# A change to a kernel

A Trainium2 kernel in raw Bass. Each change is traced through the code before it is run; then its result is given, and at the end why.

## The inputs

From the reference program:

~~~python
kernel_name = 'mk_flamingo_gated_d1_seqx_r2_1afa08'
~~~

The reference program's inputs, by name, type and shape:

~~~text
x: float32 [4, 2048, 512]
ctx_1024: float32 [4, 77, 512]
g_xattn: float32 [1]
g_ffn: float32 [1]
L0_xattn_ln_gamma: float32 [512]
L0_xattn_ln_beta: float32 [512]
L0_xattn_w_q: float32 [512, 1024]
L0_xattn_w_kv: float32 [512, 2048]
L0_xattn_w_out: float32 [1024, 512]
L0_xattn_b_out: float32 [512]
L0_xattn_gate: float32 [1]
L0_ffn_gate_w: float32 [10, 512]
L0_ffn_gate_b: float32 [10]
L0_ffn_expert_w: float32 [8, 512, 512]
L0_ffn_expert_b: float32 [8, 512]
~~~

## The kernel

This version passes the check below. Parts that the changes do not touch are left out, as marked.

~~~python
from contextlib import ExitStack
import concourse.bass as bass
from concourse import mybir
from concourse.alu_op_type import AluOpType as ALU
F32 = mybir.dt.float32
F16 = mybir.dt.float16
I32 = mybir.dt.int32
U32 = mybir.dt.uint32
ACT = mybir.ActivationFunctionType
AX_X = mybir.AxisListType.X
P = 128
D = 512
DT = D // P
HEADS = 16
DH = 64
INNER = HEADS * DH
PAIRS = INNER // P
BATCH = 4
SEQ = 2048
KEYS = 77
TOKENS = BATCH * SEQ
TILES = TOKENS // P
TPB = SEQ // P
COLS = HEADS * KEYS
KT = -(-COLS // P)
LAST = COLS - (KT - 1) * P
ROOM = P - LAST
LAST_LO = LAST + (LAST - ROOM)
# ... lines 29 to 32 left out
EXPERTS = 8
GATES = EXPERTS + 2
TOP_K = 2
# ... lines 36 to 39 left out
TABLE_ROWS = TABLE_TILES * P
# ... lines 41 to 43 left out
RANK0 = 2 * GROUP * GATES
RING = 5
PASSES = -(-(TILES + EXPERTS) // RING)
LIST = PASSES * RING
NO_TOKEN = float(TOKENS)
M_SCALE = 64.0
U_SCALE = 64.0
P_SCALE = 4096.0
G_SCALE = 64.0
W_SCALE = 64.0
PRODUCTS = ((0, 0), (0, 1), (1, 0))
# ... lines 55 to 60 stand in the diff
    whole = min(k1, KT - 1)
    yield engine.dma_start(u_sb[:, k0:whole], u[k0 * P:whole * P].rearrange("(k p) l n -> p k l n", p=P))
    if k1 == KT:
        first = (KT - 1) * P
        yield engine.dma_start(u_sb[0:LAST, KT - 1], u[first:COLS, 0:1].broadcast_to([LAST, 2, D]))
        yield engine.dma_start(u_sb[LAST:P, KT - 1, 0], u[first:first + ROOM, 1])
        yield engine.dma_start(u_sb[LAST:LAST_LO, KT - 1, 1], u[first + ROOM:COLS, 1])
class Rows:
    def __init__(self, stack, nc):
        def sb(name, shape, dt=F32):
            return stack.enter_context(nc.sbuf_tensor(name, shape, dt))
        def sem(name):
            return stack.enter_context(nc.semaphore(name))
# ... lines 74 to 80 stand in the diff
        self.rstd = sb("rstd", [P, 2, 1])
        self.minus_half = sb("minus_half", [P, 1])
        self.z = sb("z", [P, 2, D])
        self.z_parts = sb("z_parts", [P, 2, 2, D], F16)
        self.zT = sb("zT", [P, 2, 2, DT, P], F16)
        self.gate_parts = sb("gate_parts", [P, DT, 2, GATES], F16)
        self.gates = sb("gates", [P, 3])
        self.tanhs = sb("tanhs", [P, 3])
        self.ffn_gain = sb("ffn_gain", [P, 1])
        self.affine_in = sem("affine_in")
        self.half_ready = sem("half_ready")
        self.x_ln_in = [sem(f"x_ln_in{s}") for s in range(2)]
        self.stats_ready = sem("stats_ready")
        self.moments_ready = sem("moments_ready")
        self.spread_ready = sem("spread_ready")
        self.rstd_ready = sem("rstd_ready")
        self.z_ready = sem("z_ready")
        self.affine_done = sem("affine_done")
# ... lines 99 to 154 stand in the diff
        wout_in = [sem(f"wout_in{i}") for i in range(WOUT_CHUNKS)]
        small_in = sem("small_in")
        gate_rows_in = sem("gate_rows_in")
        tanh_ready = sem("tanh_ready")
        gain_ready = sem("gain_ready")
# ... lines 160 to 167 stand in the diff
        product_ready = sem("product_ready")
        hi_ready = sem("hi_ready")
        lo_ready = sem("lo_ready")
# ... lines 171 to 253 stand in the diff
            sp.dma_start(row.beta[:], ln_beta.rearrange("(a d) -> a d", a=1).broadcast_to([P, D])).then_inc(
                row.affine_in, 16)
            for i in range(2):
# ... lines 257 to 264 stand in the diff
                        sp.dma_start(row.x_ln[:, i, :], x_in[(i + 2) * P:(i + 3) * P, :]).then_inc(row.x_ln_in[i], 16)
                if n == TURNED:
                    sp.wait_ge(row.z_hi_ready, 1)
                    sp.wait_ge(row.z_lo_ready, 1)
                    sp.dma_start_transpose(out=row.zT[:, 0].rearrange("p l t q -> p (l t) q"),
                                           in_=row.z_parts[:, 0].rearrange("p l d -> p (l d)")).then_inc(row.zT_in[0], 16)
                if staged(n) is not None:
                    for piece, to in u_pieces(n):
                        sp.dma_start(to, piece).then_inc(u_stored[staged(n) % US], 16)
            sp.wait_ge(u_stored[0], u_stores(0, 0))
            sp.wait_ge(table_clear, 16)
        @block.tensor
        def _(pe):
            def bank(n):
                if n >= NB:
# ... lines 280 to 380 stand in the diff
        def _(dve):
            def measure(i, s):
                dve.wait_ge(row.x_ln_in[s], 16 * (i // 2) + 16)
                dve.bn_stats(row.stats[:, s], row.x_ln[:, s, :]).then_inc(row.stats_ready, 1)
                dve.wait_ge(row.stats_ready, i + 1)
                dve.bn_aggr(row.moments[:, s], row.stats[:, s]).then_inc(row.moments_ready, 1)
# ... lines 387 to 440 stand in the diff
                                   ALU.subtract).then_inc(wout_lo_ready, 1)
            pool.wait_ge(row.half_ready, 1)
            for i in range(2):
                pool.wait_ge(row.spread_ready, i + 1)
                pool.tensor_tensor(row.rstd[:, i], row.spread[:, i], row.minus_half[:], ALU.pow).then_inc(row.rstd_ready, 1)
            for i in range(2):
                pool.wait_ge(row.z_hi_ready, i + 1)
                pool.tensor_tensor(row.z_parts[:, i, 1, :], row.z[:, i, :], row.z_parts[:, i, 0, :],
                                   ALU.subtract).then_inc(row.z_lo_ready, 1)
            pool.wait_ge(row.spread_ready, 3)
            pool.tensor_tensor(row.rstd[:, 0], row.spread[:, 0], row.minus_half[:], ALU.pow).then_inc(row.rstd_ready, 1)
def attend(nc, ident, ident16, x_in, u_dram, m_all, u_sb, comb, gate_b,
           ln, table, placed, ones16, expert_w, w_parts, listing, expert_b, expert_bias, bias_in):
    with ExitStack() as stack:
        def sb(name, shape, dt=F32):
            return stack.enter_context(nc.sbuf_tensor(name, shape, dt))
        def psum(name, shape, dt=F32):
            return stack.enter_context(nc.psum_tensor(name, shape, dt))
        def sem(name):
            return stack.enter_context(nc.semaphore(name))
        w_raw = sb("w_raw", [P, 2, D // 2])
        gamma, beta, x_ln, z, z_parts, zT = ln.gamma, ln.beta, ln.x_ln, ln.z, ln.z_parts, ln.zT
        stats, moments, spread, rstd, minus_half = ln.stats, ln.moments, ln.spread, ln.rstd, ln.minus_half
        gate_parts, ffn_gain = ln.gate_parts, ln.ffn_gain
# ... lines 465 to 497 left out
        region = sb("region", [P, TOP_K, EXPERTS])
# ... lines 499 to 501 left out
        mine = sb("mine", [P, GROUP * TOP_K, EXPERTS])
        row = sb("row", [P, GROUP * TOP_K])
# ... lines 504 to 525 left out
        stats_ready, moments_ready, spread_ready, rstd_ready = (
            ln.stats_ready, ln.moments_ready, ln.spread_ready, ln.rstd_ready)
        z_ready, affine_done, z_hi_ready, z_lo_ready = ln.z_ready, ln.affine_done, ln.z_hi_ready, ln.z_lo_ready
# ... lines 529 to 600 left out
        block = stack.enter_context(nc.Block())
# ... lines 602 to 1283 left out
class Listing:
    def __init__(self, stack, nc):
        def sb(name, shape, dt=F32):
            return stack.enter_context(nc.sbuf_tensor(name, shape, dt))
# ... lines 1288 to 1319 left out
        last, n = self.tiles_f, 1
        for to in self.ends:
# ... lines 1322 to 1341 left out
class Choice:
    def __init__(self, stack, nc, k, x_got, sum_got, yT_banks, out_banks):
        def sem(name):
            return stack.enter_context(nc.semaphore(f"{name}_{k}"))
        def sb(name, shape, dt):
            return stack.enter_context(nc.sbuf_tensor(f"{name}_{k}", shape, dt))
# ... lines 1348 to 1362 left out
def run_experts(nc, ident, ones16, w_parts, slots, expert_bias, bias_in, got_rings, comb, x_final, table, listing):
    R = RING
    EARLY = 4
    LEAD = 4
    TURNS = 3
    with ExitStack() as stack:
        def sb(name, shape, dt=F32):
            return stack.enter_context(nc.sbuf_tensor(name, shape, dt))
# ... lines 1371 to 1409 left out
        def run(engine, c, step, lead, uses_experts=False):
# ... lines 1411 to 1426 left out
        block = stack.enter_context(nc.Block())
        @block.sync
        def _(sp):
            spots = table.rearrange("(p t) w -> p t w", p=P)
            def fetch(k, r, places, signals):
                for s, (place, signal) in enumerate(zip(places, signals)):
                    sp.dma_start(slots[:, k, r * R + s, :],
                                 spots[:, bass.ds(place, 1), :].rearrange("p a w -> p (a w)")).then_inc(signal, 16)
            def places(k, r):
                row = listing.tile_at[0:1, k, r * R:(r + 1) * R]
                return nc.values_load_multi_w_load_instructions(row, (sp.engine,), min_val=0, max_val=TABLE_TILES - 1,
                                                                skip_runtime_bounds_check_because="find_tiles clamps it")[1]
            sp.wait_ge(listing.listed, 1)
            first = places(0, 0)
            sp.wait_ge(listing.scattered[0], 16 * TOP_K * (TILES - 2 * GROUP))
            sp.wait_ge(listing.scattered[1], 16 * 2 * GROUP)
            fetch(0, 0, first, FIRST * entry_in[0:1] + (R - FIRST) * entry_in[1:2])
            for r in range(1, PASSES):
                sp.wait_ge(entry_in[0], 16 * (FIRST + R * (r - 1)))
                fetch(0, r, places(0, r), R * entry_in[0:1])
                if r == 1:
                    sp.wait_ge(listing.listed, 2)
                    sp.wait_ge(listing.scattered[2], 16 * 2 * GROUP)
                sp.wait_ge(entry_in[1], 16 * (R - FIRST + R * (r - 1)))
                fetch(1, r - 1, places(1, r - 1), R * entry_in[1:2])
            sp.wait_ge(entry_in[1], 16 * (R - FIRST + R * (PASSES - 1)))
            fetch(1, PASSES - 1, places(1, PASSES - 1), R * entry_in[1:2])
            sp.wait_ge(entry_in[0], 16 * (FIRST + R * (PASSES - 1)))
            sp.wait_ge(entry_in[1], 16 * (R - FIRST + R * PASSES))
# ... lines 1456 to 1539 left out
        def _(act):
# ... lines 1541 to 1545 left out
            def normalize(c, r, s, j):
# ... lines 1547 to 1551 left out
                act.activation(y[:, buffer(s), :], c.x_got[:, s, :], ACT.Identity, bias=own[:, 0:1],
                               scale=own[:, 1:2]).then_inc(c.y_ready, 1)
# ... lines 1554 to 1556 left out
            for c in choices:
                def step(r, s, live, _):
# ... lines 1559 to 1570 left out
        def _(dve):
# ... lines 1572 to 1598 left out
            def name_out(c, r, s, j, first_tiles):
# ... lines 1600 to 1606 left out
                if c.k == 0:
                    dve.tensor_scalar(c.token_out[:, s, :], own, 2.0, 1.0, ALU.mult, ALU.add).then_inc(
# ... lines 1609 to 1611 left out
            def finish(c, r, s, j):
# ... lines 1613 to 1616 left out
                dve.scalar_tensor_tensor(result[:, s, :], c.out_bank[buffer(s)][:], own, biased[:, buffer(s), :],
                                         ALU.mult, ALU.add).then_inc(c.result_ready, 1)
# ... lines 1619 to 1624 left out
            for c in choices:
                def step(r, s, live, pass_experts):
# ... lines 1627 to 1644 left out
                tiles = run(dve, c, step, R, uses_experts=True)
def flamingo_block(nc, x, ctx_1024, g_xattn, g_ffn, L0_xattn_ln_gamma, L0_xattn_ln_beta, L0_xattn_w_q,
                   L0_xattn_w_kv, L0_xattn_w_out, L0_xattn_b_out, L0_xattn_gate, L0_ffn_gate_w, L0_ffn_gate_b,
                   L0_ffn_expert_w, L0_ffn_expert_b, identity, out):
    x_in = x.rearrange("b s d -> (b s) d")
    x_final = out.rearrange("b s d -> (b s) d")
    u_dram = nc.dram_tensor("u_dram", [BATCH, COLS, 2, D], F16, kind="Internal").ap()
    comb = nc.dram_tensor("comb", [TOKENS, 2 * D], F32, kind="Internal").ap()
    table = nc.dram_tensor("table", [TABLE_ROWS, 4], F32, kind="Internal").ap()
    with ExitStack() as stack:
        ident = stack.enter_context(nc.sbuf_tensor("ident", [P, P], F32))
# ... lines 1656 to 1679 stand in the diff
        bias_in = stack.enter_context(nc.semaphore("bias_in"))
        expert_bias = u_sb[:].rearrange("p k l n -> p (k l n)")[:, 0:2 * EXPERTS * D].bitcast(F32).rearrange(
            "p (e n) -> p e n", e=EXPERTS)
        attend(nc, ident, ident16, x_in, u_dram, m_all, u_sb, comb,
               L0_ffn_gate_b, row, table, placed, ones16, L0_ffn_expert_w, w_parts, listing, L0_ffn_expert_b, expert_bias,
               bias_in)
        slots = stack.enter_context(nc.sbuf_tensor("slots", [P, TOP_K, LIST, 4], F32))
        got_rings = [stack.enter_context(nc.sbuf_tensor("one_ring", [P, RING, D], F32)),
                     stack.enter_context(nc.sbuf_tensor("two_ring", [P, RING, 2, D], F32))]
        run_experts(nc, ident, ones16, w_parts, slots, expert_bias, bias_in, got_rings, comb, x_final, table, listing)
_INS = ['x', 'ctx_1024', 'g_xattn', 'g_ffn', 'L0_xattn_ln_gamma', 'L0_xattn_ln_beta', 'L0_xattn_w_q',
# ... lines 1691 to 1708 left out
~~~

## The check

Each version is built for the chip and then run in the instruction-level simulator with its race detector on. The run must end, and the outputs must be finite and agree with the reference within bounds. A version can fail by a data race, a semaphore race, a deadlock, NaN or inf, wrong values, a read of memory that it has not written, or a refusal by the build. The simulator fills memory that was never written with NaN and refuses most reads of bytes that still belong to an earlier tile. The race detector takes semaphore waits and drains, with what follows from them, as order. Queue order serves between TensorE's matmuls and transposes, except in the row-tile case below; on another engine it does not order a compute instruction's write after an earlier compute instruction's read, whatever the distance. It also counts as data races, when nothing orders them, two engines on one PSUM bank and 32-partition quadrant, reads included; two matmuls from different row tiles of one tiling mode into one bank and quadrant; and two Pool instructions in which different Q7 cores both read or both write the same 16 partitions, the cores being counted from each operand's start partition. A wait on an engine's compute instruction covers its earlier compute instructions. Most reads of SBUF or PSUM bytes last written under another tensor's name are refused, padding included.

## Change 1, to the kernel above

~~~diff
--- before.py
+++ after.py
@@ -55,6 +55,7 @@
 REGION = DT * 2 * COLS
 REGIONS = BATCH + 1
 W_STEP = COLS
+FOLD_SLOTS = 4
 def load_u(engine, u_sb, u_dram, b, g):
     u = u_dram[bass.ds(b, 1)].rearrange("a r l n -> (a r) l n")
     k0, k1 = PT_GROUPS[g]
@@ -74,7 +75,7 @@
         self.gamma = sb("gamma", [P, D])
         self.beta = sb("beta", [P, D])
         self.x_ln = sb("x_ln", [P, 2, D])
-        self.u_stored = [sem(f"u_stored{i}") for i in range(8)]
+        self.u_stored = [sem(f"u_stored{i}") for i in range(FOLD_SLOTS)]
         self.stats = sb("stats", [P, 2, 6])
         self.moments = sb("moments", [P, 2, 2])
         self.spread = sb("spread", [P, 2, 1])
@@ -99,56 +100,70 @@
         self.z_hi_ready = sem("z_hi_ready")
         self.z_lo_ready = sem("z_lo_ready")
         self.zT_in = [sem(f"zT_in{s}") for s in range(2)]
-def fold_context(nc, ident, wq, wkv, wout, b_out, gate, g_xattn, ctx, arena, m_all, u_dram, u_sb, table,
-                 x_in, ln_gamma, ln_beta, gate_w, g_ffn, row):
-    NB = 8
-    US = 8
+def fold_context(nc, ident, identity, ident16, ones16, wq, wkv, wout, b_out, gate, g_xattn, ctx, arena, m_all, u_dram,
+                 u_sb, table, x_in, ln_gamma, ln_beta, gate_w, g_ffn, row):
+    NB = 4
+    US = FOLD_SLOTS
     FILL = 66
     FILLS = TABLE_TILES // FILL
-    MEASURED, NORMALIZED, SPLIT, TURNED, THIRD = 4, 10, 18, 26, 30
-    C_SCALE, W16, K_SCALE = 16.0, 64.0, 16.0
+    MEASURED, NORMALIZED, SPLIT, TURNED, THIRD = 2, 5, 9, 13, 15
+    C_SCALE, W16, V_SCALE = 16.0, 64.0, 16.0
+    K_SCALE, WQ_SCALE = 2.0, M_SCALE * DH ** -0.5 / 2.0
     KV_CHUNKS, WQ_CHUNKS, WOUT_CHUNKS = 4, 2, 2
     PER_CHUNK = PAIRS // WOUT_CHUNKS
     PAIR_KEYS = 2 * KEYS
-    G0 = DT
-    K0 = G0 + 1
-    V0 = K0 + PAIRS
-    WQ0 = V0 + PAIRS
-    M0 = WQ0 + PAIRS
-    NM = DT * HEADS
-    U0 = M0 + NM
-    NU = BATCH * KT
+    TWOS = PAIRS // 2
+    KD = KT // 2
+    NU = BATCH * KD
     CK = BATCH * KEYS
     HALVES = (slice(0, DH), slice(DH, P))
+    SEQ = [("ctx", n) for n in range(DT // 2)] + [("k", n) for n in range(TWOS)] + [("gates", 0)]
+    SEQ += [("wq", n) for n in range(TWOS)]
+    for n in range(TWOS):
+        SEQ += [("v", n)] + [("m", 4 * n + k) for k in range(4)]
+    for n in range(NU):
+        SEQ += [("u", n)]
+        if n % KD < 4:
+            SEQ += [("m", 4 * TWOS + n - n // KD)]
+    AT = {job: n for n, job in enumerate(SEQ)}
     with ExitStack() as stack:
         def sb(name, shape, dt=F32):
             return stack.enter_context(nc.sbuf_tensor(name, shape, dt))
         def sem(name):
             return stack.enter_context(nc.semaphore(name))
         CHUNK = 2 * DT * D
+        def chunk_at(region, half):
+            a = region * REGION + half * (REGION // 2)
+            return arena[:, a:a + CHUNK]
+        def as_raw(chunk):
+            return chunk.bitcast(F32).rearrange("p (t n) -> p t n", t=DT)
+        def as_parts(chunk):
+            return chunk.rearrange("p (l t n) -> p l t n", l=2, t=DT)
         k_parts = arena[:, 0:2 * PAIRS * CK].rearrange("p (l m c) -> p l m c", l=2, m=PAIRS)
-        at = [2 * PAIRS * CK] + [REGION + n * CHUNK for n in range(KV_CHUNKS - 1 + WQ_CHUNKS)]
-        raws = [arena[:, a:a + CHUNK].bitcast(F32).rearrange("p (t n) -> p t n", t=DT) for a in at]
-        raw_kv, raw_wq = raws[:KV_CHUNKS], raws[KV_CHUNKS:]
-        at = REGION + (KV_CHUNKS - 1 + WQ_CHUNKS) * CHUNK
-        kvw_parts = arena[:, at:at + KV_CHUNKS * CHUNK].rearrange("p (c l t n) -> p c l t n", c=KV_CHUNKS, l=2, t=DT)
-        at += KV_CHUNKS * CHUNK
+        raw_kv = [as_raw(chunk_at(0, 1)), as_raw(chunk_at(1, 0))] * 2
+        raw_wq = [as_raw(chunk_at(2, 0)), as_raw(chunk_at(3, 0))]
+        kvw_parts = [as_parts(chunk_at(*where)) for where in ((4, 0), (4, 1), (1, 1), (2, 1))]
+        at = 3 * REGION + REGION // 2
         ctxT = arena[:, at:at + 2 * DT * CK].rearrange("p (l t c) -> p l t c", l=2, t=DT)
+        at = REGION // 2 + CHUNK
+        fill = arena[:, at:at + 2 * FILL * 4].bitcast(F32).rearrange("p (r w) -> p r w", w=4)
+        ones_row = arena[0:1, at + 2 * FILL * 4:at + 2 * FILL * 4 + KEYS]
         lent = u_sb[:].rearrange("p k l n -> p (k l n)")
         ctx_sb = lent[0:KEYS, 0:2 * BATCH * D].bitcast(F32).rearrange("p (b d) -> p b d", b=BATCH)
-        gate_rows = lent[0:GATES, 2 * BATCH * D:2 * (BATCH + 1) * D].bitcast(F32)
         raw_wout = lent[:, 0:2 * PAIRS * D].bitcast(F32).rearrange("p (m n) -> p m n", m=PAIRS)
-        v_block = sb("v_block", [P, 2, BATCH, COLS], F16)
+        at = 2 * PAIRS * D
+        bias = lent[0:1, at:at + 2 * D].bitcast(F32)
+        gate_rows = lent[0:GATES, at + 2 * D:at + 4 * D].bitcast(F32)
+        v_block = sb("v_block", [P, 2, BATCH, KT * P], F16)
         wout_parts = sb("wout_parts", [P, PAIRS, 2, D], F16)
+        u_stage = sb("u_stage", [P, US, 2, 2, D], F16)
         wq_parts = sb("wq_parts", [P, 2, PAIRS, D], F16)
-        u_stage = wq_parts[:].rearrange("p l m n -> p (l m n)").rearrange("p (u l n) -> p u l n", u=US, l=2)
-        fill = sb("fill", [P, FILL, 4])
-        bias = sb("bias", [1, D])
         bias_parts = sb("bias_parts", [1, 2, D], F16)
-        ones_row = sb("ones_row", [1, KEYS], F16)
         gates, tanhs = row.gates, row.tanhs
         u_gain = sb("u_gain", [P, 1])
-        banks = [stack.enter_context(nc.psum_tensor(f"fold{i}", [P, 512], F32)) for i in range(NB)]
+        tanh_half = sb("tanh_half", [P, 1])
+        banks = [stack.enter_context(nc.psum_tensor(f"fold{i}", [P, 2, 512], F32)) for i in range(NB)]
+        ident_in = sem("ident_in")
         ctx_in = sem("ctx_in")
         kv_in = [sem(f"kv_in{i}") for i in range(KV_CHUNKS)]
         wq_in = [sem(f"wq_in{i}") for i in range(WQ_CHUNKS)]
@@ -160,8 +175,9 @@
         ones_ready = sem("ones_ready")
         bias_hi_ready = sem("bias_hi_ready")
         bias_lo_ready = sem("bias_lo_ready")
-        chunk_hi_ready = sem("chunk_hi_ready")
-        chunk_lo_ready = sem("chunk_lo_ready")
+        kvw_hi_ready = sem("kvw_hi_ready")
+        kvw_lo_ready = sem("kvw_lo_ready")
+        wout_hi_ready = sem("wout_hi_ready")
         wout_scaled = sem("wout_scaled")
         wout_lo_ready = sem("wout_lo_ready")
         v_clear = sem("v_clear")
@@ -171,83 +187,80 @@
         u_stored = row.u_stored
         fill_ready = sem("fill_ready")
         table_clear = sem("table_clear")
-        def by_head(to, part, m, a):
-            h = 2 * m + a
-            return to[HALVES[a], part, :, h * KEYS:(h + 1) * KEYS]
-        def u_job(n):
-            b, k = divmod(n, KT)
-            return b, k, P if k < KT - 1 else LAST
         def staged(n):
-            b, k, _ = u_job(n)
+            b, j = divmod(n, KD)
             if b == 0:
-                return 0 if k == KT - 1 else None
-            return n - KT + 1
-        def job(n):
-            bank = banks[n % NB]
-            if n == G0:
-                return [(row.gate_parts[:, :, 0, :], row.gate_parts[:, :, 1, :], row.gate_parts[:, :, 0, :],
-                         bank[:, 0:DT * GATES].rearrange("p (t g) -> p t g", t=DT), G_SCALE)]
-            if n < K0:
-                return [(ctxT[:, 0, n], ctxT[:, 1, n], ctxT[:, 0, n], bank[:, 0:CK], C_SCALE)]
-            if n < V0:
-                m = n - K0
-                return [(k_parts[:, 0, m], k_parts[:, 1, m], k_parts[:, 0, m], bank[:, 0:CK], K_SCALE / (C_SCALE * W16))]
-            if n < WQ0:
-                m = n - V0
-                return [(by_head(v_block, 0, m, a), by_head(v_block, 1, m, a), by_head(v_block, 0, m, a),
-                         bank[HALVES[a], 0:CK].rearrange("p (b j) -> p b j", b=BATCH), K_SCALE / (C_SCALE * W16))
-                        for a in range(2)]
-            if n < M0:
-                m = n - WQ0
-                return [(wq_parts[:, 0, m], wq_parts[:, 1, m], wq_parts[:, 0, m], bank[:], W16)]
-            if n < U0:
-                t, h = divmod(n - M0, HEADS)
-                cols = slice(h * KEYS, (h + 1) * KEYS)
-                hi = m_all[:, :, t, 0, cols]
-                return [(hi, m_all[:, :, t, 1, cols], hi, bank[:, 0:CK].rearrange("p (b j) -> p b j", b=BATCH),
-                         M_SCALE * DH ** -0.5 / (K_SCALE * W16))]
-            _, k, rows = u_job(n - U0)
-            q = staged(n - U0)
-            to = u_sb[:, k] if q is None else u_stage[0:rows, q % US]
-            return [(to[:, 0], to[:, 1], to[:, 0], bank[0:rows, :], u_gain[0:rows, :])]
+                return 0 if j == KD - 1 else None
+            return n - KD + 1
+        def head_of(to, h):
+            return to[:, :, h * KEYS:(h + 1) * KEYS]
+        def job(what, n):
+            bank = banks[AT[what, n] % NB]
+            keys = bank[:, :, 0:CK]
+            two = slice(2 * n, 2 * n + 2)
+            if what == "ctx":
+                return [(ctxT[:, 0, two], ctxT[:, 1, two], keys, C_SCALE)]
+            if what == "k":
+                return [(k_parts[:, 0, two], k_parts[:, 1, two], keys, K_SCALE / (C_SCALE * W16))]
+            if what == "gates":
+                return [(row.gate_parts[:, :, 0, :], row.gate_parts[:, :, 1, :],
+                         bank[:, 0, 0:DT * GATES].rearrange("p (t g) -> p t g", t=DT), G_SCALE)]
+            if what == "wq":
+                return [(wq_parts[:, 0, two], wq_parts[:, 1, two], bank[:], WQ_SCALE)]
+            if what == "v":
+                return [(head_of(v_block[half, 0], 4 * n + 2 * k + a), head_of(v_block[half, 1], 4 * n + 2 * k + a),
+                         bank[half, k, 0:CK].rearrange("p (b j) -> p b j", b=BATCH), V_SCALE / (C_SCALE * W16))
+                        for k in range(2) for a, half in enumerate(HALVES)]
+            if what == "m":
+                t, m = divmod(n, PAIRS)
+                hi, lo = (m_all[:, :, t, part, m * PAIR_KEYS:(m + 1) * PAIR_KEYS].rearrange("p b (a j) -> p a b j", a=2)
+                          for part in range(2))
+                return [(hi, lo, keys.rearrange("p a (b j) -> p a b j", b=BATCH), 1.0)]
+            q = staged(n)
+            to = u_sb[:, two] if q is None else u_stage[:, q % US]
+            return [(to[:, :, 0], to[:, :, 1], bank[:], u_gain[:])]
         def u_pieces(n):
-            b, k, rows = u_job(n)
+            b, j = divmod(n, KD)
+            k = 2 * j
             stage = u_stage[:, staged(n) % US]
+            if b > 0 and j < KD - 1:
+                return [(stage, u_dram[b, k * P:(k + 2) * P].rearrange("(k p) l n -> p k l n", p=P))]
             if b > 0:
-                return [(stage[0:rows], u_dram[b, k * P:k * P + rows])]
-            return [(stage[0:LAST, 0:1].broadcast_to([LAST, 2, D]), u_sb[0:LAST, k]),
-                    (stage[0:ROOM, 1], u_sb[LAST:P, k, 0]),
-                    (stage[ROOM:LAST, 1], u_sb[LAST:LAST_LO, k, 1])]
+                return [(stage[:, 0], u_dram[b, k * P:(k + 1) * P]), (stage[0:LAST, 1], u_dram[b, (k + 1) * P:COLS])]
+            return [(stage[:, 0], u_sb[:, k]),
+                    (stage[0:LAST, 1, 0:1].broadcast_to([LAST, 2, D]), u_sb[0:LAST, k + 1]),
+                    (stage[0:ROOM, 1, 1], u_sb[LAST:P, k + 1, 0]),
+                    (stage[ROOM:LAST, 1, 1], u_sb[LAST:LAST_LO, k + 1, 1])]
         def u_stores(slot, last):
             return 16 * sum(len(u_pieces(n)) for n in range(NU) if staged(n) in range(slot, last + 1, US))
-        def stage_free(engine, n):
-            q = staged(n - U0) if n >= U0 else None
-            if q is not None and q >= US:
-                engine.wait_ge(u_stored[q % US], u_stores(q % US, q - US))
         row.u_stores = [u_stores(s, NU) for s in range(US)]
         block = stack.enter_context(nc.Block())
         @block.sync
         def _(sp):
             def load_columns(to, src, c, signal):
                 sp.dma_start(to, src[:, c * D:(c + 1) * D].rearrange("(t p) n -> p t n", p=P)).then_inc(signal, 16)
+            sp.dma_start(ident[:], identity).then_inc(ident_in, 16)
             sp.dma_start(ctx_sb[:], ctx.rearrange("b j d -> j b d")).then_inc(ctx_in, 16)
+            for c in range(2):
+                load_columns(raw_kv[c], wkv, c, kv_in[c])
+            for c in range(WQ_CHUNKS):
+                load_columns(raw_wq[c], wq, c, wq_in[c])
+            sp.dma_start(gate_rows[:], gate_w).then_inc(gate_rows_in, 16)
+            for c in range(2, KV_CHUNKS):
+                sp.wait_ge(kvw_lo_ready, 2 * (c - 1))
+                load_columns(raw_kv[c], wkv, c, kv_in[c])
             sp.dma_start(gates[:, 0:1], gate.rearrange("(a b) -> a b", a=1).broadcast_to([P, 1])).then_inc(small_in, 16)
             sp.dma_start(gates[:, 1:2], g_xattn.rearrange("(a b) -> a b", a=1).broadcast_to([P, 1])).then_inc(small_in, 16)
             sp.dma_start(gates[:, 2:3], g_ffn.rearrange("(a b) -> a b", a=1).broadcast_to([P, 1])).then_inc(small_in, 16)
             sp.dma_start(bias[:], b_out.rearrange("(a d) -> a d", a=1)).then_inc(small_in, 16)
-            sp.dma_start(gate_rows[:], gate_w).then_inc(gate_rows_in, 16)
-            for c in range(KV_CHUNKS):
-                load_columns(raw_kv[c], wkv, c, kv_in[c])
-            for c in range(WQ_CHUNKS):
-                load_columns(raw_wq[c], wq, c, wq_in[c])
-            sp.wait_ge(product_ready, K0)
+            sp.wait_ge(product_ready, AT["ctx", DT // 2 - 1] + 1)
             for c in range(WOUT_CHUNKS):
                 sp.dma_start(raw_wout[:, c * PER_CHUNK:(c + 1) * PER_CHUNK],
                              wout[c * PER_CHUNK * P:(c + 1) * PER_CHUNK * P, :].rearrange("(m p) n -> p m n", p=P)).then_inc(
                                  wout_in[c], 16)
             sp.wait_ge(fill_ready, 2)
             sp.dma_start(table.rearrange("(p c r) w -> p c (r w)", p=P, c=FILLS),
-                         fill[:].rearrange("p r w -> p (r w)").unsqueeze(1).broadcast_to([P, FILLS, FILL * 4]),
+                         fill.rearrange("p r w -> p (r w)").unsqueeze(1).broadcast_to([P, FILLS, FILL * 4]),
                          ).then_inc(table_clear, 16)
             sp.dma_start(row.gamma[:], ln_gamma.rearrange("(a d) -> a d", a=1).broadcast_to([P, D])).then_inc(
                 row.affine_in, 16)
@@ -257,8 +270,8 @@
                 sp.dma_start(row.x_ln[:, i, :], x_in[i * P:(i + 1) * P, :]).then_inc(row.x_ln_in[i], 16)
             for n in range(NU):
                 if staged(n) is not None:
-                    sp.wait_ge(hi_ready, U0 + n + 1)
-                    sp.wait_ge(lo_ready, U0 + n + 1)
+                    sp.wait_ge(hi_ready, AT["u", n] + 1)
+                    sp.wait_ge(lo_ready, AT["u", n] + 1)
                 if n == NORMALIZED:
                     for i in range(2):
                         sp.wait_ge(row.z_ready, i + 1)
@@ -280,101 +293,132 @@
                     pe.wait_ge(hi_ready, n - NB + 1)
                     pe.wait_ge(lo_ready, n - NB + 1)
                 return banks[n % NB]
-            pe.wait_ge(ctx_in, 16)
-            for t in range(DT):
-                out = bank(t)
-                for b in range(BATCH):
-                    last = pe.transpose(out[:, b * KEYS:(b + 1) * KEYS], ctx_sb[:, b, t * P:(t + 1) * P],
-                                        ident[0:KEYS, 0:KEYS])
-                last.then_inc(product_ready, 1)
-            out = bank(G0)
-            pe.wait_ge(gate_rows_in, 16)
-            for t in range(DT):
-                last = pe.transpose(out[:, t * GATES:(t + 1) * GATES], gate_rows[:, t * P:(t + 1) * P],
-                                    ident[0:GATES, 0:GATES])
-            last.then_inc(product_ready, 1)
-            pe.wait_ge(hi_ready, DT)
-            pe.wait_ge(lo_ready, DT)
-            for m in range(2 * PAIRS):
-                out = bank(K0 + m)
+            def turn_ctx(n, out):
+                for t in range(2):
+                    for b in range(BATCH):
+                        last = pe.transpose(out[:, t, b * KEYS:(b + 1) * KEYS],
+                                            ctx_sb[:, b, (2 * n + t) * P:(2 * n + t + 1) * P], ident[0:KEYS, 0:KEYS])
+                return last
+            def project(m, out):
                 c, col = divmod(m * P, D)
-                pe.wait_ge(chunk_hi_ready, c + 1)
-                pe.wait_ge(chunk_lo_ready, c + 1)
+                for h in range(2):
+                    pe.wait_ge(kvw_hi_ready, 2 * c + h + 1)
+                    pe.wait_ge(kvw_lo_ready, 2 * c + h + 1)
+                    for k in range(2):
+                        for t in range(2 * h, 2 * h + 2):
+                            for wp, cp in PRODUCTS:
+                                last = pe.matmul(out[:, k, 0:CK], kvw_parts[c][:, wp, t, col + k * P:col + (k + 1) * P],
+                                                 ctxT[:, cp, t, :], start=(t == 0 and (wp, cp) == PRODUCTS[0]),
+                                                 stop=(t == DT - 1 and (wp, cp) == PRODUCTS[-1]))
+                return last
+            def turn_gates(out):
+                pe.wait_ge(gate_rows_in, 16)
                 for t in range(DT):
-                    for wp, cp in PRODUCTS:
-                        last = pe.matmul(out[:, 0:CK], kvw_parts[:, c, wp, t, col:col + P], ctxT[:, cp, t, :],
-                                         start=(t == 0 and (wp, cp) == PRODUCTS[0]),
-                                         stop=(t == DT - 1 and (wp, cp) == PRODUCTS[-1]))
-                last.then_inc(product_ready, 1)
-            for m in range(PAIRS):
-                out = bank(WQ0 + m)
-                c, col = divmod(m * P, D)
+                    last = pe.transpose(out[:, 0, t * GATES:(t + 1) * GATES], gate_rows[:, t * P:(t + 1) * P],
+                                        ident[0:GATES, 0:GATES])
+                return last
+            def turn_wq(n, out):
+                c, col = divmod(2 * n * P, D)
                 pe.wait_ge(wq_in[c], 16)
-                for t in range(DT):
-                    last = pe.transpose(out[:, t * P:(t + 1) * P], raw_wq[c][:, t, col:col + P], ident[:])
-                last.then_inc(product_ready, 1)
-            pe.wait_ge(hi_ready, M0)
-            pe.wait_ge(lo_ready, M0)
-            for n in range(0, NM, 2):
-                t, h = divmod(n, HEADS)
-                m = h // 2
-                outs = [bank(M0 + n), bank(M0 + n + 1)]
+                for k in range(2):
+                    for t in range(DT):
+                        last = pe.transpose(out[:, k, t * P:(t + 1) * P], raw_wq[c][:, t, col + k * P:col + (k + 1) * P],
+                                            ident[:])
+                return last
+            def multiply_m(n, out):
+                t, m = divmod(n, PAIRS)
                 for wp, kp in PRODUCTS:
                     for a, half in enumerate(HALVES):
-                        last = pe.matmul(outs[a][:, 0:CK], wq_parts[half, wp, m, t * P:(t + 1) * P], k_parts[half, kp, m, :],
+                        last = pe.matmul(out[:, a, 0:CK], wq_parts[half, wp, m, t * P:(t + 1) * P], k_parts[half, kp, m, :],
                                          start=((wp, kp) == PRODUCTS[0]), stop=((wp, kp) == PRODUCTS[-1]))
-                        if (wp, kp) == PRODUCTS[-1]:
-                            last.then_inc(product_ready, 1)
-            pe.wait_ge(ones_ready, 1)
-            pe.wait_ge(bias_lo_ready, 1)
-            for n in range(NU):
-                b, k, rows = u_job(n)
-                if b == 0:
-                    c = (k * P + rows - 1) // PAIR_KEYS // PER_CHUNK
-                    pe.wait_ge(chunk_hi_ready, KV_CHUNKS + c + 1)
-                    pe.wait_ge(wout_lo_ready, c + 1)
-                out = bank(U0 + n)
-                for m in range((k * P + rows - 1) // PAIR_KEYS, k * P // PAIR_KEYS - 1, -1):
-                    mine = min(rows, (m + 1) * PAIR_KEYS - k * P)
-                    for vp, wp in PRODUCTS:
-                        last = pe.matmul(out[0:mine, :], v_block[:, vp, b, k * P:k * P + mine], wout_parts[:, m, wp, :],
-                                         start=((vp, wp) == PRODUCTS[0]), stop=((vp, wp) == PRODUCTS[-1]))
-                        if k == 0 and (vp, wp) == PRODUCTS[0]:
-                            for part in range(2):
-                                pe.matmul(out[0:KEYS, :], ones_row[:], bias_parts[:, part], start=False, stop=False)
+                return last
+            def multiply_u(n, out):
+                b, j = divmod(n, KD)
+                if n == 0:
+                    pe.wait_ge(ones_ready, 1)
+                    pe.wait_ge(bias_lo_ready, 1)
+                for k in range(2 * j, 2 * j + 2):
+                    keys = min(COLS, (k + 1) * P)
+                    if b == 0:
+                        c = (keys - 1) // PAIR_KEYS // PER_CHUNK
+                        pe.wait_ge(wout_hi_ready, c + 1)
+                        pe.wait_ge(wout_lo_ready, c + 1)
+                    for m in range((keys - 1) // PAIR_KEYS, k * P // PAIR_KEYS - 1, -1):
+                        mine = P if (m + 1) * PAIR_KEYS >= keys else (m + 1) * PAIR_KEYS - k * P
+                        for vp, wp in PRODUCTS:
+                            last = pe.matmul(out[0:mine, k - 2 * j, :], v_block[:, vp, b, k * P:k * P + mine],
+                                             wout_parts[:, m, wp, :],
+                                             start=((vp, wp) == PRODUCTS[0]), stop=((vp, wp) == PRODUCTS[-1]))
+                            if k == 0 and (vp, wp) == PRODUCTS[0]:
+                                for part in range(2):
+                                    pe.matmul(out[0:KEYS, 0, :], ones_row, bias_parts[:, part], start=False, stop=False)
+                return last
+            pe.wait_ge(ident_in, 16)
+            pe.wait_ge(ctx_in, 16)
+            for at, (what, n) in enumerate(SEQ):
+                out = bank(at)
+                if what == "ctx":
+                    last = turn_ctx(n, out)
+                elif what == "k":
+                    if n == 0:
+                        pe.wait_ge(hi_ready, AT["ctx", DT // 2 - 1] + 1)
+                        pe.wait_ge(lo_ready, AT["ctx", DT // 2 - 1] + 1)
+                    last = project(2 * n, out)
+                elif what == "gates":
+                    last = turn_gates(out)
+                elif what == "wq":
+                    last = turn_wq(n, out)
+                elif what == "v":
+                    last = project(PAIRS + 2 * n, out)
+                elif what == "m":
+                    if n < PAIRS:
+                        pe.wait_ge(hi_ready, AT["wq", n // 2] + 1)
+                        pe.wait_ge(lo_ready, AT["wq", n // 2] + 1)
+                    last = multiply_m(n, out)
+                else:
+                    if n == 0:
+                        pe.wait_ge(hi_ready, AT["v", TWOS - 1] + 1)
+                        pe.wait_ge(lo_ready, AT["v", TWOS - 1] + 1)
+                    last = multiply_u(n, out)
                 last.then_inc(product_ready, 1)
-        def jobs(first, end):
-            return [("job", n) for n in range(first, end)]
-        ORDER = (jobs(0, K0) + [("chunk", 0), ("chunk", 1)] + jobs(K0, K0 + 4) + [("chunk", 2)]
-                 + jobs(K0 + 4, K0 + 8) + [("chunk", 3)] + jobs(K0 + 8, M0 + 8) + [("chunk", 4)]
-                 + jobs(M0 + 8, M0 + 20) + [("chunk", 5)] + jobs(M0 + 20, U0 + NU))
+        AFTER = {("ctx", DT // 2 - 1): [("kvw", 0), ("kvw", 1), ("kvw", 2), ("kvw", 3)], ("k", 2): [("kvw", 4), ("kvw", 5)],
+                 ("wq", 1): [("kvw", 6), ("kvw", 7)], ("wq", 3): [("wout", 0)], ("v", 0): [("gains", 0)],
+                 ("v", 1): [("wout", 1)]}
+        ORDER = [step for job_ in SEQ for step in [job_] + AFTER.get(job_, [])]
         @block.scalar
         def _(act):
-            act.wait_ge(small_in, 64)
-            act.activation(tanhs[:], gates[:], ACT.Tanh).then_inc(tanh_ready, 1)
-            act.mul(bias_parts[:, 0], bias[:], W16).then_inc(bias_hi_ready, 1)
+            act.wait_ge(row.half_ready, 1)
+            act.activation(tanh_half[:], row.minus_half[:], ACT.Tanh)
             for what, n in ORDER:
-                if what == "chunk" and n < KV_CHUNKS:
-                    act.wait_ge(kv_in[n], 16)
-                    act.mul(kvw_parts[:, n, 0], raw_kv[n], W16).then_inc(chunk_hi_ready, 1)
+                if what == "kvw":
+                    c, h = divmod(n, 2)
+                    act.wait_ge(kv_in[c], 16)
+                    act.mul(kvw_parts[c][:, 0, 2 * h:2 * h + 2], raw_kv[c][:, 2 * h:2 * h + 2], W16).then_inc(kvw_hi_ready, 1)
                     continue
-                if what == "chunk":
-                    c = n - KV_CHUNKS
-                    pairs = slice(c * PER_CHUNK, (c + 1) * PER_CHUNK)
-                    act.wait_ge(wout_in[c], 16)
-                    act.mul(wout_parts[:, pairs, 0, :], raw_wout[:, pairs], W16).then_inc(chunk_hi_ready, 1)
+                if what == "wout":
+                    pairs = slice(n * PER_CHUNK, (n + 1) * PER_CHUNK)
+                    act.wait_ge(wout_in[n], 16)
+                    act.mul(wout_parts[:, pairs, 0, :], raw_wout[:, pairs], W16).then_inc(wout_hi_ready, 1)
                     continue
-                if n == V0:
+                if what == "gains":
+                    act.wait_ge(small_in, 64)
+                    act.activation(tanhs[:], gates[:], ACT.Tanh).then_inc(tanh_ready, 1)
+                    act.mul(bias_parts[:, 0], bias[:], W16).then_inc(bias_hi_ready, 1)
+                    continue
+                if what == "v" and n == 0:
                     act.wait_ge(v_clear, 1)
-                if n == U0:
-                    act.wait_ge(gain_ready, 1)
-                if n == U0 + SPLIT:
-                    for i in range(2):
-                        act.wait_ge(row.affine_done, i + 1)
-                        act.copy(row.z_parts[:, i, 0, :], row.z[:, i, :]).then_inc(row.z_hi_ready, 1)
-                stage_free(act, n)
-                act.wait_ge(product_ready, n + 1)
-                for hi, lo, hi_there, sums, scale in job(n):
+                if what == "u":
+                    if n == 0:
+                        act.wait_ge(gain_ready, 1)
+                    if n == SPLIT:
+                        for i in range(2):
+                            act.wait_ge(row.affine_done, i + 1)
+                            act.copy(row.z_parts[:, i, 0, :], row.z[:, i, :]).then_inc(row.z_hi_ready, 1)
+                    q = staged(n)
+                    if q is not None and q >= US:
+                        act.wait_ge(u_stored[q % US], u_stores(q % US, q - US))
+                act.wait_ge(product_ready, AT[what, n] + 1)
+                for hi, lo, sums, scale in job(what, n):
                     last = act.activation(hi, sums, ACT.Copy, scale=scale)
                 last.then_inc(hi_ready, 1)
         @block.vector
@@ -387,54 +431,65 @@
                 dve.wait_ge(row.moments_ready, i + 1)
                 dve.tensor_scalar(row.spread[:, s], row.moments[:, s, 1:2], 1.0 + EPS, EPS * EPS, ALU.mult,
                                   ALU.add).then_inc(row.spread_ready, 1)
-            dve.memset(ones_row[:], C_SCALE).then_inc(ones_ready, 1)
             dve.memset(row.minus_half[:], -0.5).then_inc(row.half_ready, 1)
-            dve.wait_ge(tanh_ready, 1)
-            dve.scalar_tensor_tensor(u_gain[:], tanhs[:, 0:1], U_SCALE / (K_SCALE * W16), tanhs[:, 1:2], ALU.mult,
-                                     ALU.mult).then_inc(gain_ready, 1)
-            dve.tensor_scalar(row.ffn_gain[:], tanhs[:, 2:3], 1.0 / W_SCALE, None, ALU.mult)
-            dve.wait_ge(bias_hi_ready, 1)
-            dve.scalar_tensor_tensor(bias_parts[:, 1], bias[:], W16, bias_parts[:, 0], ALU.mult,
-                                     ALU.subtract).then_inc(bias_lo_ready, 1)
+            dve.memset(ones_row, C_SCALE).then_inc(ones_ready, 1)
+            dve.memset(ones16[:], 1.0)
+            dve.wait_ge(ident_in, 16)
+            dve.tensor_copy(ident16[:], ident[:])
             for what, n in ORDER:
-                if what == "chunk":
-                    if n < KV_CHUNKS:
-                        dve.wait_ge(chunk_hi_ready, n + 1)
-                        dve.scalar_tensor_tensor(kvw_parts[:, n, 1].rearrange("p t n -> p (t n)"),
-                                                 raw_kv[n].rearrange("p t n -> p (t n)"), W16,
-                                                 kvw_parts[:, n, 0].rearrange("p t n -> p (t n)"), ALU.mult,
-                                                 ALU.subtract).then_inc(chunk_lo_ready, 1)
+                if what == "kvw":
+                    c, h = divmod(n, 2)
+                    dve.wait_ge(kvw_hi_ready, n + 1)
+                    dve.scalar_tensor_tensor(kvw_parts[c][:, 1, 2 * h:2 * h + 2].rearrange("p t n -> p (t n)"),
+                                             raw_kv[c][:, 2 * h:2 * h + 2].rearrange("p t n -> p (t n)"), W16,
+                                             kvw_parts[c][:, 0, 2 * h:2 * h + 2].rearrange("p t n -> p (t n)"), ALU.mult,
+                                             ALU.subtract).then_inc(kvw_lo_ready, 1)
                     continue
-                if n == U0:
-                    dve.wait_ge(gain_ready, 1)
-                if n == U0 + MEASURED:
-                    for i in range(2):
-                        measure(i, i)
-                if n == U0 + NORMALIZED:
-                    dve.wait_ge(row.affine_in, 32)
-                    for i in range(2):
-                        dve.scalar_tensor_tensor(row.z[:, i, :], row.x_ln[:, i, :], row.moments[:, i, 0:1], row.gamma[:],
-                                                 ALU.subtract, ALU.mult).then_inc(row.z_ready, 1)
-                    for i in range(2):
-                        dve.wait_ge(row.rstd_ready, i + 1)
-                        dve.wait_ge(row.z_ready, i + 1)
-                        dve.scalar_tensor_tensor(row.z[:, i, :], row.z[:, i, :], row.rstd[:, i], row.beta[:], ALU.mult,
-                                                 ALU.add).then_inc(row.affine_done, 1)
-                if n == U0 + THIRD:
-                    measure(2, 0)
-                dve.wait_ge(hi_ready, n + 1)
-                for hi, lo, hi_there, sums, scale in job(n):
-                    last = dve.scalar_tensor_tensor(lo, sums, scale, hi_there, ALU.mult, ALU.subtract)
+                if what == "wout":
+                    continue
+                if what == "gains":
+                    dve.wait_ge(tanh_ready, 1)
+                    dve.scalar_tensor_tensor(u_gain[:], tanhs[:, 0:1], U_SCALE / (V_SCALE * W16), tanhs[:, 1:2], ALU.mult,
+                                             ALU.mult).then_inc(gain_ready, 1)
+                    dve.tensor_scalar(row.ffn_gain[:], tanhs[:, 2:3], 1.0 / W_SCALE, None, ALU.mult)
+                    dve.wait_ge(bias_hi_ready, 1)
+                    dve.scalar_tensor_tensor(bias_parts[:, 1], bias[:], W16, bias_parts[:, 0], ALU.mult,
+                                             ALU.subtract).then_inc(bias_lo_ready, 1)
+                    continue
+                if what == "u":
+                    if n == 0:
+                        dve.wait_ge(gain_ready, 1)
+                    if n == MEASURED:
+                        for i in range(2):
+                            measure(i, i)
+                    if n == NORMALIZED:
+                        dve.wait_ge(row.affine_in, 32)
+                        for i in range(2):
+                            dve.scalar_tensor_tensor(row.z[:, i, :], row.x_ln[:, i, :], row.moments[:, i, 0:1], row.gamma[:],
+                                                     ALU.subtract, ALU.mult).then_inc(row.z_ready, 1)
+                        for i in range(2):
+                            dve.wait_ge(row.rstd_ready, i + 1)
+                            dve.wait_ge(row.z_ready, i + 1)
+                            dve.scalar_tensor_tensor(row.z[:, i, :], row.z[:, i, :], row.rstd[:, i], row.beta[:], ALU.mult,
+                                                     ALU.add).then_inc(row.affine_done, 1)
+                    if n == THIRD:
+                        measure(2, 0)
+                dve.wait_ge(hi_ready, AT[what, n] + 1)
+                for hi, lo, sums, scale in job(what, n):
+                    if what == "m":
+                        last = dve.tensor_tensor(lo, sums, hi, ALU.subtract)
+                    else:
+                        last = dve.scalar_tensor_tensor(lo, sums, scale, hi, ALU.mult, ALU.subtract)
                 last.then_inc(lo_ready, 1)
         @block.gpsimd
         def _(pool):
-            pool.memset(fill[:], 0.0).then_inc(fill_ready, 1)
+            pool.memset(fill, 0.0).then_inc(fill_ready, 1)
             pool.wait_ge(fill_ready, 1)
             pool.memset(fill[:, :, 0:1], NO_TOKEN).then_inc(fill_ready, 1)
             pool.memset(v_block[:].rearrange("p l b c -> p (l b c)").bitcast(F32), 0.0).then_inc(v_clear, 1)
             for c in range(WOUT_CHUNKS):
                 pairs = slice(c * PER_CHUNK, (c + 1) * PER_CHUNK)
-                pool.wait_ge(chunk_hi_ready, KV_CHUNKS + c + 1)
+                pool.wait_ge(wout_hi_ready, c + 1)
                 pool.tensor_scalar(raw_wout[:, pairs], raw_wout[:, pairs], W16, None, ALU.mult).then_inc(wout_scaled, 1)
                 pool.wait_ge(wout_scaled, c + 1)
                 pool.tensor_tensor(wout_parts[:, pairs, 1, :], raw_wout[:, pairs], wout_parts[:, pairs, 0, :],
@@ -1656,24 +1711,12 @@
         ident16 = stack.enter_context(nc.sbuf_tensor("ident16", [P, P], F16))
         ones16 = stack.enter_context(nc.sbuf_tensor("ones16", [P, P], F16))
         placed = stack.enter_context(nc.sbuf_tensor("placed", [P, TOP_K * EXPERTS], F16))
-        ident_in = stack.enter_context(nc.semaphore("ident_in"))
-        ident16_ready = stack.enter_context(nc.semaphore("ident16_ready"))
-        with nc.Block() as block:
-            @block.sync
-            def _(sp):
-                sp.dma_start(ident[:], identity).then_inc(ident_in, 16)
-            @block.vector
-            def _(dve):
-                dve.wait_ge(ident_in, 16)
-                dve.tensor_copy(ident16[:], ident[:]).then_inc(ident16_ready, 1)
-                dve.memset(ones16[:], 1.0).then_inc(ident16_ready, 1)
-                dve.wait_ge(ident16_ready, 2)
         arena = stack.enter_context(nc.sbuf_tensor("arena", [P, REGIONS * REGION], F16))
         m_all = arena[:, REGION:].rearrange("p (b t l c) -> p b t l c", b=BATCH, t=DT, l=2)
         w_parts = arena[:, 0:EXPERTS * DT * W_STEP].rearrange("p (e x) -> p e x", x=W_STEP)
         u_sb = stack.enter_context(nc.sbuf_tensor("u_sb", [P, KT, 2, D], F16))
         row = Rows(stack, nc)
-        fold_context(nc, ident, L0_xattn_w_q, L0_xattn_w_kv, L0_xattn_w_out, L0_xattn_b_out, L0_xattn_gate,
+        fold_context(nc, ident, identity, ident16, ones16, L0_xattn_w_q, L0_xattn_w_kv, L0_xattn_w_out, L0_xattn_b_out, L0_xattn_gate,
                      g_xattn, ctx_1024, arena, m_all, u_dram, u_sb, table,
                      x_in, L0_xattn_ln_gamma, L0_xattn_ln_beta, L0_ffn_gate_w, g_ffn, row)
         listing = Listing(stack, nc)
~~~

### Trace

1. Hunks in order.
- FOLD_SLOTS = 4; `u_stored` shrinks from 8 to 4 semaphores.
- Setup of `fold_context`: NB = 4 double banks, US = 4, new scales, job list SEQ with index AT. Weight chunks move to half regions of `arena`. `fill`, `ones_row`, `bias` and `gate_rows` move into lent bytes. `v_block` is padded to KT*P, `u_stage` becomes its own tensor, `tanh_half` and `ident_in` are new.
- Semaphores: `chunk_*` splits into `kvw_hi/lo_ready` and `wout_hi_ready`.
- `job`, `staged` and `u_pieces` now work on pairs.
- sync: the identity load moves in, and kv chunks 2 and 3 reload used raw buffers behind `kvw_lo_ready`.
- tensor: one loop over SEQ. ACT and DVE: ORDER with AFTER. Pool: renamed waits.
- Top level: the identity block is removed.

2. Constants: COLS = 1232, KT = 10, LAST = 80, ROOM = 48, REGION = 9856, REGION//2 = 4928, CHUNK = 4096, CK = 308. SEQ indices: ctx 0-1, k 2-5, gates 6, wq 7-10, v0 11, m0-m3 12-15, v1 16, m4-m7 17-20, v2 21, m8-m11 22-25, v3 26, m12-m15 27-30, then u0 at 31.

3. Arena map in F16 elements. `k_parts` is 0-4928. raw_kv[0] and [2] are 4928-9024, `fill` 9024-9552, `ones_row` 9552-9629. raw_kv[1] and [3] are 9856-13952. kvw_parts[2] is 14784-18880. raw_wq[0] is 19712-23808, kvw_parts[3] 24640-28736, raw_wq[1] 29568-33664, `ctxT` 34496-36960, kvw_parts[0] 39424-43520, kvw_parts[1] 44352-48448. None of these overlap each other beyond the intended reuse.

4. `m_all` begins at 9856. Job m n writes t = n//8 in all four batches. t = 0 and 1 are the first half of regions 1-4, written by m0-m15. t = 2 and 3 are the second halves, written by m16 onward, after v3. Second-half tenants (kvw_parts[1..3], `ctxT`) are last read by PE at v3 or earlier, and `act.wait_ge(product_ready, AT[what, n] + 1)` covers those reads.

5. First-half tenants at m0: raw_wq[0], raw_wq[1] and kvw_parts[0] are read by PE at wq3 and k1 at the latest, before m0. product_ready >= 13 closes them. raw_kv[3] is different, because its readers are ACT and DVE, in steps ("kvw", 6) and ("kvw", 7).

6. Is that DVE read ordered before ACT's m0 write? kvw 6 on DVE reads `raw_kv[c][:, 2 * h:2 * h + 2]` with c = 3, h = 0, elements 9856-11904. m0 on ACT writes `hi` at t = 0, m = 0, b = 0, elements 9856-10010. The bytes overlap.
DVE's order is wq1 (8), kvw 6, kvw 7, wq2 (9), wq3 (10), v0 (11), m0. ACT's wait at m0 is product_ready >= 13.
PE at m0 (position 12) takes `bank(12)`: hi_ready and lo_ready >= 12 - 4 + 1 = 9. The ninth lo increment is DVE's wq1, which comes before kvw 6. The extra wait `AT["wq", n // 2] + 1` at n = 0 gives 8.
PE at v0 projects m = 8, so c = 2 and kvw_lo_ready >= 5 then 6. Increments seven and eight belong to kvw 6 and 7; they are asked for only at v2 (c = 3), position 21.

7. Other routes into ACT before m0: `v_clear` comes from Pool's first memsets. `wout_in[0]` is issued by sync after kvw_lo_ready >= 4 and product_ready >= 2. `small_in` 64 is issued after kvw_lo_ready >= 4. `half_ready` is an early DVE memset. kv_in[3] precedes the read and proves nothing about it. None reaches DVE's kvw 6. At m1, `bank(13)` asks lo_ready >= 10, which is DVE's wq2, behind kvw 7, so m1 onward is covered. m0 alone is one job short.

8. ACT's own kvw 6 read before its m0 write has the same shape: PE's hi_ready >= 9 covers ACT's wq1 only. The Trainium skill page "Trainium Architecture — The Big Picture" says engines run in parallel and meet only through semaphores, so PE's and ACT's progress holds no DVE read in place. In time DVE is likely finished, since PE must run v0 first, but nothing makes it so.

9. The earlier reloads: sync waits kvw_lo_ready >= 2 for chunk 2 and >= 4 for chunk 3. DVE's lo step waits on hi, so ACT's and DVE's reads of the old raw chunks are both covered. That reuse holds.

10. Lent bytes of `u_sb` (10240 elements): raw_wout 0-8192 replaces `ctx_sb` after product_ready >= 2, by which time both ctx turns are done. `bias` is 8192-9216 and `gate_rows` 9216-10240, rewritten only by u4. u0 writes 0-2048 and u1 2048-4096 after wout_lo_ready >= 1, which covers Pool's reads of pairs 0-3. u2 asks for chunk 1 (767//154 = 4), so elements from 4096 are free as well.

11. PSUM: four tensors of two banks fill the eight. In `multiply_m` the two row tiles write banks a = 0 and a = 1, so no cross-row-tile conflict arises. Each job's PE waits on both hi and lo of the job four back.

12. Padding: k = 9 uses v_block columns 1152-1280, zeroed by Pool's memset, and m = 7 takes mine = P. All 128 rows are therefore written before `hi` and `lo` are formed.

13. Space per partition: arena 98560, u_sb 20480, identity group 1056, Rows 20752, v_block 20480, wout_parts, u_stage and wq_parts 3 x 16384 = 49152, bias_parts 2048, two scalars 8. The total is 212536 against about 212,800. Rounding the small tensors to 32 bytes adds about 230, which still fits.

14. Stage slots: ACT waits `u_stores(q % US, q - US)`, and DVE's write follows through hi_ready. Scales: K 2.0 times WQ 64/8/2 = 4 gives 8 = M_SCALE * DH ** -0.5, so m at scale 1.0 is right. Removed waits: `ident` is guarded by `ident_in` on PE and DVE. `ident16` and `ones16` show no reader inside this block.

15. Progress: kvw 4 and 5 follow k2 on ACT and DVE, and v0 needs them later. kv chunk 2 needs only kvw_lo_ready 2. No cycle shows.

16. Weighing: space, banks, values and progress hold. The fault found is the write of m0's `hi` over raw_kv[3] while DVE's kvw 6 read (and ACT's own) is unordered with it. It lacks order on every schedule, so the forecast is that the race detector reports a data race in SBUF at `arena`.

Verdict before the run: it fails with a data race (chance of passing: 19 in 100).

### Result

The version failed with a data race.

~~~text
RaceCondition: Single-core race (core 0)
WRITE(arena) without proper synchronization with prior op READ(arena) which is DVE instruction #20, but this WRITE is only synchronized with DVE instructions through #19.
Prior Instruction I-1225 : DVE TensorScalarPtr wait:S[kvw_hi_ready]>=7 out=[dt.float16@arena_set+26688:[[49280, 128], [1, 1024]]] in=[dt.float32@arena_set+4928:[[24640, 128], [1, 1024]], 64, dt.float16@arena_set+24640:[[49280, 128], [1, 1024]]] op0=AluOpType.mult reverse0=False op1=AluOpType.subtract reverse1=False apply_transpose=False is_tensor_scalar_addr=False is_scalar_tensor_tensor=True is_tensor_tensor_scan=False negate_second_output=False  update:S[kvw_lo_ready]++1
Current Instruction I-1050 : ACT Activation wait:S[product_ready]>=13 out=[dt.float16@arena_set+9856:[[49280, 128], [77, 2], [9856, 4], [1, 77]]] in=[dt.float32@fold0_set:[[1024, 128], [512, 2], [1, 308]], 0, 1, 0] func=ActivationFunctionType.Copy  update:S[hi_ready]++1
~~~

## Trying a fix

Steps 6 to 8 found it: I-1225 is DVE's kvw 6 reading `raw_kv[3]`, I-1050 is ACT's m0 `hi`, and "through #19" is the ninth lo, wq1. ACT needs `kvw_lo_ready` at 8; DVE's kvw 7 follows ACT's eighth `kvw_hi_ready`, so that wait closes both engines' reads.

~~~diff
--- before.py
+++ after.py
@@ -408,4 +408,6 @@
                 if what == "v" and n == 0:
                     act.wait_ge(v_clear, 1)
+                if what == "m" and n == 0:
+                    act.wait_ge(kvw_lo_ready, 2 * KV_CHUNKS)
                 if what == "u":
                     if n == 0:
~~~

All eight kvw steps precede m0 in `ORDER` on both engines, and none needs a product of m0, so the wait can be met. The count of 8 is the semaphore's total. DVE's m0 `lo` follows ACT's `hi_ready`, hence the same wait. Other first-half tenants are read last by PE before m0. No bytes or semaphores are added. The remaining risk is a fault that this race hid in the later u jobs or left-out blocks. Chance of passing: 83 in 100.

The patched version passed the check.

The run confirms that a wait for `kvw_lo_ready` at 8 before m0 closes the race and that no second fault was hidden behind it; the patched version was not run on a chip. The patch cures the fault. It gives up only the chance that ACT's m0 runs beside DVE's kvw 6 or 7, and keeps the whole change. The try says that ACT needs the count 8, but by the code 7 is enough, untested: in the bytes of `raw_kv[3]`, m0 writes elements 9856-10010 (`hi`) and 11088-11242 (`lo`), all within the half that kvw 6 reads, and the jobs from m1 on come after kvw 7. The same wait on PE ahead of m0's product would serve too, untested.

## Why change 1 failed

The deciding rule, from the code and the message, is that a chain of semaphore waits or drains must reach the last read of bytes before another engine writes them again. The old kernel also kept raw kv chunks at `REGION`; there `pe.wait_ge(lo_ready, M0)` before the first M product covered every kv chunk step. By the Trainium skill's overview page, engines meet only through semaphores, so a late DVE on a chip could read overwritten weights.

The trace in hindsight. Step 6 decided it, and the run bears it out. Step 7's finding that m1 is covered by `lo_ready` >= 10 recounts correctly.

Step 1 is wrong on one name: `gate_rows` does not move into lent bytes, since the old kernel already cut it from `lent`; only its offset changes. The verdict does not rest on it.

Step 8's second pair, ACT's own kvw reads against its m0 write, is not named by the message. It is likely a race by the checker's queue rule, not run alone, and the patch's wait covers it too. The patched version settles the space, bank, value and progress doubts for the simulator.

To carry over. When a barrier on all earlier jobs is replaced by per-job waits, list every reader of the bytes that the first later write reuses, split steps outside the job counter included, and check that the counted increment comes after each read.
